# A change to a kernel

A Trainium2 kernel in raw Bass. Each change is traced through the code before it is run; then its result is given, and at the end why.

## The inputs

From the reference program:

~~~python
kernel_name = 'mk_decoder_postln_d1_seqx_r2_2adac8'
~~~

The reference program's inputs, by name, type and shape:

~~~text
x: float32 [16, 224, 512]
ctx_1024: float32 [16, 750, 512]
L0_attn_ln_gamma: float32 [512]
L0_attn_ln_beta: float32 [512]
L0_attn_w_qkv: float32 [512, 3072]
L0_attn_w_out: float32 [1024, 512]
L0_attn_log_temp: float32 [1]
L0_xattn_Wq: float32 [512, 512]
L0_xattn_bq: float32 [512]
L0_xattn_Wk: float32 [512, 512]
L0_xattn_bk: float32 [512]
L0_xattn_Wv: float32 [512, 512]
L0_xattn_bv: float32 [512]
L0_xattn_We: float32 [512, 512]
L0_xattn_be: float32 [512]
L0_ffn_ln1_weight: float32 [512]
L0_ffn_ln1_bias: float32 [512]
L0_ffn_ln2_weight: float32 [512]
L0_ffn_ln2_bias: float32 [512]
L0_ffn_qkv_weight: float32 [768, 512]
L0_ffn_proj_weight: float32 [512, 512]
L0_ffn_router_weight: float32 [512, 8]
L0_ffn_moe_w1: float32 [8, 512, 1024]
L0_ffn_moe_w2: float32 [8, 1024, 512]
~~~

## The kernel

This version passes the check below. Parts that the changes do not touch are left out, as marked.

~~~python
import math
from contextlib import ExitStack, contextmanager
import concourse.bass as bass
from concourse import mybir
F32 = mybir.dt.float32
BF16 = mybir.dt.bfloat16
I32 = mybir.dt.int32
U32 = mybir.dt.uint32
I16 = mybir.dt.int16
U8 = mybir.dt.uint8
ALU = mybir.AluOpType
ACT = mybir.ActivationFunctionType
# ... lines 13 to 17 left out
P = 128
NB, NS, D = 16, 224, 512
# ... lines 20 to 24 left out
HALF = NS // 2
NCTX, MT = 750, 6
MC = NCTX // MT
H2, DH2 = 16, 32
# ... lines 29 to 57 left out
class Chain:
    def __init__(self, eng, sem, base=0):
        self.eng, self.sem, self.base, self.n = eng, sem, base, 0
    def link(self, ins):
        ins.then_inc(self.sem, 1)
        self.n += 1
        self.eng.wait_ge(self.sem, self.base + self.n)
# ... lines 65 to 72 left out
def decoder_kernel(nc, a, out):
    V, S, G, PE = nc.vector, nc.scalar, nc.gpsimd, nc.tensor
    ctx = ExitStack()
    phase = Phases(nc)
    with ctx:
        arenas = []
        def open_arena(name, size, st):
            arenas.append((st.enter_context(nc.sbuf_tensor(name, [P, size // 4], F32)), {"low": 0, "high": size}))
            st.callback(arenas.pop)
        def own(name, shape, dt=F32, st=ctx):
            return st.enter_context(nc.sbuf_tensor(name, shape, dt))
        def sb(name, shape, dt=F32, st=ctx, side="low"):
            arena, ends = arenas[-1]
            words = -(-math.prod(shape[1:]) * SIZE[dt] // 32) * 8
            was = ends[side]
            at = was if side == "low" else was - 4 * words
            ends[side] = at + 4 * words if side == "low" else at
            now = ends[side]
            assert ends["low"] <= ends["high"], (name, ends)
            def release():
                assert ends[side] == now, f"{name} is not the last buffer"
                ends[side] = was
            st.callback(release)
            used = math.prod(shape[1:]) * SIZE[dt] // 4
            flat = arena[0:shape[0], at // 4:at // 4 + used].bitcast(dt)
            if len(shape) == 2:
                return flat
            letters = "abcd"[:len(shape) - 1]
            sizes = dict(zip(letters, shape[1:]))
            return flat.rearrange(f"p ({' '.join(letters)}) -> p {' '.join(letters)}", **sizes)
        def ps(name, shape, dt=F32, st=ctx):
            return st.enter_context(nc.psum_tensor(name, shape, dt))
# ... lines 105 to 116 left out
        ones = own("ones", [P, P])
# ... lines 118 to 128 left out
        psum = ps("psum", [P, 8, D])
# ... lines 130 to 218 left out
        def normalised(prefix, rows, stat, then=None, measured=False):
# ... lines 220 to 246 left out
        def cols(*ns):
# ... lines 248 to 475 left out
        with ExitStack() as st:
# ... lines 477 to 493 left out
            with phase("qd", "mm", "lv", "mv", "dm", "mt", "cl") as (block, (mm_done, lv_ready, moved, d_mm, max_taken, cleared)):
                @block.tensor
                def _(pe):
# ... lines 497 to 505 left out
                    def dots_of(p, b):
# ... lines 507 to 511 left out
                        for half in range(2):
                            for j in range(2):
                                at = slice(DH1 * j, DH1 * (j + 1))
                                rows = slice(b * NS + half * HALF, b * NS + (half + 1) * HALF)
# ... lines 516 to 613 left out
        with ExitStack() as st:
# ... lines 615 to 620 left out
            with phase("dq", "g0", "g1", "us", "mm", "rr", "rl", "tp", "lv", "ex", "rs", "s0", "s1") as (block, (
# ... lines 622 to 645 left out
                def _(dve):
# ... lines 647 to 650 left out
                    def below_largest(b, u, pr):
# ... lines 652 to 654 left out
                        dve.wait_ge(exp_done, n + 1)
# ... lines 656 to 672 left out
                def _(pool):
                    for n in range(NB * NP):
# ... lines 675 to 680 left out
                        G.tensor_scalar(top_g[:, n % 2, :], rm16[:, n % 2, :], col("below")[0:HALF], 1.0, ALU.add, ALU.mult).then_inc(top_ready, 1)
                @block.scalar
                def _(act):
                    act.sem_inc(exp_done, 2 * NP)
                    with act.Fori(0, NB // 2) as pair:
                        i = pair * 2
                        for u in range(2):
                            for pr in range(NP):
                                n = (i + u) * NP + pr
                                act.wait_ge(lv_ready, n + 1 + DB)
                                act.wait_ge(exp_done, n + (2 * NP - 1))
# ... lines 692 to 696 left out
                                last.then_inc(exp_done, 1)
                            act.wait_ge(exp_done, (i + u) * NP + 3 * NP)
# ... lines 699 to 739 left out
        with ExitStack() as st:
# ... lines 741 to 751 left out
            with phase("av", "l0", "l1", "sm", "ex", "ab", "tr", "at", "pv", "kp") as (block, (
# ... lines 753 to 757 left out
                def _(sp):
                    with sp.Fori(0, NB // 2) as pair:
                        for u in range(2):
                            b = pair * 2 + u
                            sp.wait_ge(exp_done, b * NP + NP)
# ... lines 763 to 768 left out
                def _(act):
# ... lines 770 to 773 left out
                    def body(b, u, first):
                        act.wait_ge(loaded[u], load_count(b, u))
                        for pr in range(NP):
                            n = b * NP + pr
                            act.wait_ge(a_ready, n + 1)
                            S.activation(e[:, pr % 2, :, :], d8[:, u, 2 * pr:2 * pr + 2, :], ACT.Exp,
                                         scale=col("minus_s_d")[0:HALF]).then_inc(exp_done, 1)
# ... lines 781 to 783 left out
                    act.sem_inc(exp_done, 2 * NP)
# ... lines 785 to 788 left out
                def _(dve):
# ... lines 790 to 794 left out
                    def body(b, u, first):
# ... lines 796 to 798 left out
                        for pr in range(NP):
                            n = b * NP + pr
                            dve.wait_ge(exp_done, n + 1 + 2 * NP)
# ... lines 802 to 815 left out
                def _(pe):
                    def values(b, u, pr):
                        n = b * NP + pr
                        pe.wait_ge(aT_ready, n + 1)
                        pe.wait_ge(kept, n + 1)
                        for j in range(2):
                            h = 2 * pr + j
                            for mt in range(2):
                                last = PE.matmul(psum[DH1 * j:DH1 * j + DH1, 4 + pr % 4, 0:NS], vb[:, u, mt, h * DH1:(h + 1) * DH1],
                                                 aT[:, pr % 2, j, mt * NS:(mt + 1) * NS], start=(mt == 0), stop=(mt == 1))
                        last.then_inc(pv_done, 1)
# ... lines 827 to 854 left out
        with ExitStack() as st:
            lv = sb("out_levels", [P, IN1 // P, LG * P], I16, st)
            with phase("ow", "lv", "oq", "mm", "ym") as (block, (levelled, oq_ready, mm_done, max_taken)):
                @block.vector
                def _(dve):
# ... lines 860 to 863 left out
                    for c in range(NCH1):
                        rows = slice(c * LG * P, (c + 1) * LG * P)
                        if c >= 1:
                            dve.wait_ge(oq_ready, c)
                        V.tensor_scalar(lv[:, :, :], oT[:, :, rows], col("off_o"), col("c_o"), ALU.add, ALU.mult).then_inc(levelled, 1)
                        dve.wait_ge(levelled, c + 1)
                        V.tensor_copy(oq[:, :, rows], lv[:, :, :]).then_inc(oq_ready, 1)
# ... lines 871 to 962 left out
        L2 = ExitStack()
        SCALE2 = 1.0 / math.sqrt(DH2)
        GH = P // DH2
        NG2 = H2 // GH
        NK = NCTX + 2
        HC = NK // 2
        TP = MT // 2
# ... lines 970 to 975 left out
        kT_h, kT_l = (own("k_T_" + n, [P, NG2, NK], F32R, L2) for n in ("high", "rest"))
        open_arena("arena_2", 96 * 1024, L2)
        We = sb("We", [P, KC, D], F32, L2)
        bias = sb("bias_qk_by_partition", [P, 2, NG2], F32, L2)
        bvT = sb("bias_v_by_partition", [P, KC], F32, L2)
        be = sb("bias_e", [HALF, D], F32, L2)
        onesb = sb("ones_bf16", [P, MC + 3], BF16, L2)
        rmx = sb("score_row_max", [HALF, 2, 2, GH], F32, L2)
        mm2 = sb("score_row_max_of_both", [HALF, 2, GH], F32, L2)
        nmx = sb("minus_row_max_two_parts", [HALF, 2, GH, DH2], BF16, L2)
        mxT = sb("minus_row_max_T", [P, NS], BF16, L2)
        x1_r = sb("x1_rows", [HALF, 2, D], F32, L2)
        y2 = sb("x1_rows_then_out_rows", [HALF, 2, 2, D], F32, L2)
        inv = sb("inverse_sums", [P, NS], F32, L2)
        o2T = sb("out_T", [P, NG2, NS], F32, L2)
        vR = sb("v_rows", [MC, 2, MT, D], F32, L2)
        ctx_r = sb("ctx_rows", [MC, MT, D], F32, L2)
        def rows_of_context(b):
            return a["ctx_1024"][bass.ds(b, 1)].rearrange("a (t p) d -> p (a t) d", p=MC)
        def rows_of_x1(b):
            return x1_d[bass.ts(b, NS), :].rearrange("(t p) d -> p t d", p=HALF)
        with ExitStack() as st:
            W = {n: sb(f"W{n}", [P, KC, D], F32, st) for n in "qkv"}
            with phase("w2", "w", "h", "z", "be", "bf", "r") as (block, (w_in, high, zeroed, be_mm, be_read, rows_in)):
                @block.sync
                def _(sp):
                    for n in "qkv":
                        sp.dma_start(W[n][:, :, :], a["L0_xattn_W" + n].rearrange("(k p) n -> p k n", p=P)).then_inc(w_in, 16)
                    sp.dma_start(We[:, :, :], a["L0_xattn_We"].rearrange("(k p) n -> p k n", p=P)).then_inc(w_in, 16)
# ... lines 1005 to 1007 left out
                    sp.dma_start(be[:, :], a["L0_xattn_be"].partition_broadcast(HALF)).then_inc(w_in, 16)
                    sp.dma_start(ctx_r[:, :, :], rows_of_context(0)).then_inc(rows_in, 16)
                    sp.dma_start(x1_r[:, :, :], rows_of_x1(0)).then_inc(rows_in, 16)
                    for u in range(2):
                        sp.dma_start(y2[:, u, :, :], rows_of_x1(u)).then_inc(rows_in, 16)
# ... lines 1013 to 1025 left out
                def _(dve):
# ... lines 1027 to 1029 left out
                    V.tensor_tensor(be[:, :], psum[0:HALF, 0, :], be[:, :], ALU.add)
                    for i, n in enumerate("qkv"):
                        dve.wait_ge(high, i + 1)
                        V.tensor_tensor(Wl[n][:, :, :], W[n][:, :, :], Wh[n][:, :, :].bitcast(F32), ALU.subtract)
        prob = sb("exps_by_key", [MC, TP, GH, 2 * NS], F32, L2)
        ROUNDS, ADDS = 2, 4
        some_exps = sb("exps_added_over_tiles_0_to_3_and_4_to_5", [MC, ROUNDS, GH, NS], F32, L2)
        C, Q, K, VV, O, M = "ctx", "q", "k", "v", "out", "max"
# ... lines 1038 to 1056 stand in the diff
            if unit[0] == M or unit in OF_THIS_BATCH:
                return True
            return not first if unit[0] == O else not last
        def batch_of(unit, b_before, b, b_next):
            if unit[0] == M or unit in OF_THIS_BATCH:
# ... lines 1062 to 1078 stand in the diff
                s_mm, exp_done, paired, sum_mm, av_mm, attended, o_mm, o_read, dch, r2_out)):
            y_in = (y_in0, y_in1)
            def loop(eng, first, body, final):
                first()
                body(0, 0, True, False)
# ... lines 1084 to 1087 left out
            def y_count(b, u):
                return b * 8 + (16 if u == 0 else 8)
# ... lines 1090 to 1094 left out
            def ctx_places(k, ctx_to, x_to):
# ... lines 1096 to 1100 left out
                return [(x_to[:, :, (k - MT) * HALF:(k - MT + 1) * HALF], slice(0, HALF))]
# ... lines 1102 to 1104 left out
            def _(sp):
                def load_rows(b):
                    sp.wait_ge(c_mm, b * NC2)
                    fence(sp)
                    sp.dma_start(ctx_r[:, :, :], rows_of_context(b)).then_inc(ctx_in, 16)
                    sp.dma_start(x1_r[:, :, :], rows_of_x1(b)).then_inc(x_in, 16)
# ... lines 1111 to 1117 stand in the diff
                    store(before, 1 - u)
                    if more:
                        load_rows(b + 2)
                    sp.wait_ge(r2_out, b * 16)
                    fence(sp)
                    load_y(b + 1, 1 - u)
                for here in (ctx_in, x_in, *y_in):
# ... lines 1125 to 1132 left out
                for b in (NB - 2, NB - 1):
                    store(b, b % 2)
                sp.wait_ge(r2_out, 16 * NB)
            @block.gpsimd
            def _(pool):
# ... lines 1138 to 1151 stand in the diff
                                        pool.wait_ge(paired, n * ADDS + (ADDS + 1 + s))
                                        G.tensor_tensor(some_exps[:, 0, :, :], some_exps[:, 0, :, :], prob[:, 1, :, s * NS:(s + 1) * NS],
                                                        ALU.add).then_inc(paired, 1)
            @block.tensor
            def _(pe):
                def three(to, wh, wl, xh, xl):
                    for k in range(KC):
                        PE.matmul(to, wh(k), xh(k), start=(k == 0), stop=False)
                        PE.matmul(to, wh(k), xl(k), start=False, stop=False)
                        last = PE.matmul(to, wl(k), xh(k), start=False, stop=(k == KC - 1))
                    return last
                def unit(kind, i, at, b, u):
                    if kind == M:
                        pe.wait_ge(nmx_ready, b * NG2 + (i + 1))
                        for half in range(2):
                            last = PE.transpose(psum[:, at, :].bitcast(BF16)[:, half * HALF:(half + 1) * HALF],
                                                nmx[:, half, :, :].rearrange("p j d -> p (j d)"), identb[0:HALF, 0:HALF])
                        last.then_inc(t_mm, 1)
                    elif kind == C:
                        if i == 0:
                            pe.wait_ge(ctx_in, b * 16 + 16)
                        if i == MT:
                            pe.wait_ge(x_in, b * 16 + 16)
                        n = MC if i < MT else HALF
                        to = ctx_psum(i, at)
                        for c in range(KC):
                            rows = ctx_r[:, i, c * P:(c + 1) * P] if i < MT else x1_r[:, i - MT, c * P:(c + 1) * P]
                            last = PE.transpose(to[:, c, :], rows, ident[0:n, 0:n])
                        last.then_inc(c_mm, 1)
                    elif kind == Q:
                        pe.wait_ge(c_rest, b * NC2 + NC2)
                        cols = slice(i * P, (i + 1) * P)
                        three(psum[:, at, 0:NS], lambda k: Wh["q"][:, k, cols], lambda k: Wl["q"][:, k, cols],
                              lambda k: x1T_h[:, k, :], lambda k: x1T_l[:, k, :]).then_inc(q_mm, 1)
                    elif kind == K:
                        pe.wait_ge(c_rest, b * NC2 + (MT if i % 2 else -(-HC // MC)))
                        cols = slice(i // 2 * P, (i // 2 + 1) * P)
                        keys = slice((i % 2) * HC, (i % 2 + 1) * HC)
                        three(psum[:, at, 0:HC], lambda k: Wh["k"][:, k, cols], lambda k: Wl["k"][:, k, cols],
                              lambda k: ctxT_h[:, k, keys], lambda k: ctxT_l[:, k, keys]).then_inc(k_mm, 1)
                    elif kind == VV:
                        pe.wait_ge(c_rest, b * NC2 + (i // 2 + 1))
                        keys, cols = slice(i // 2 * MC, (i // 2 + 1) * MC), slice(i % 2 * DV2, (i % 2 + 1) * DV2)
                        three(psum[0:MC, at, 0:DV2], lambda k: ctxT_h[:, k, keys], lambda k: ctxT_l[:, k, keys],
# ... lines 1196 to 1203 stand in the diff
                        pe.wait_ge(t_moved, b * NG2 + (i + 1))
                    elif kind == C:
                        pe.wait_ge(c_rest, b * NC2 + (i + 1))
                    elif kind == Q:
                        pe.wait_ge(q_moved, b * NG2 + (i + 1))
                    elif kind == K:
                        pe.wait_ge(k_moved, b * (2 * NG2) + (i + 1))
# ... lines 1211 to 1217 stand in the diff
                        return
                    earlier, back = earlier_in_bank(what, first, last)
                    if earlier is not None and back:
                        emptied(*earlier, batch_of(earlier, None, b_before, b))
                    elif earlier is not None:
                        emptied(*earlier, batch_of(earlier, b_before, b, b_next))
                    unit(kind, i, bank(what), batch_of(what, b_before, b, b_next), u)
                def row_max(g, i):
                    half, c = i // 2, i % 2
                    for n, (q_, k_) in enumerate(((qT_h, kT_h), (qT_h, kT_l), (qT_l, kT_h))):
                        for j in range(GH):
                            rows = slice(DH2 * j, DH2 * (j + 1))
                            last = PE.matmul(psum[0:HALF, j, 0:HC], q_[rows, g, half * HALF:(half + 1) * HALF], k_[rows, g, c * HC:(c + 1) * HC],
                                             start=(n == 0), stop=(n == 2))
                    last.then_inc(r_mm, 1)
                def scores(g, t):
                    for s in range(2):
                        keys = slice((2 * t + s) * MC, (2 * t + s + 1) * MC)
                        for n, (k_, q_) in enumerate(((kT_h, qT_h), (kT_h, qT_l), (kT_l, qT_h))):
                            for j in range(GH):
                                rows = slice(DH2 * j, DH2 * (j + 1))
                                PE.matmul(psum[0:MC, j, s * NS:(s + 1) * NS], k_[rows, g, keys], q_[rows, g, :], start=(s == 0 and n == 0), stop=False)
                    for s in range(2):
                        for j in range(GH):
                            rows = slice(DH2 * j, DH2 * (j + 1))
                            last = PE.matmul(psum[0:MC, j, s * NS:(s + 1) * NS], onesb[rows, 0:MC], mxT[rows, :], start=False, stop=(s == 1))
                    last.then_inc(s_mm, 1)
                def values(u, g, t):
                    for s in range(2):
# ... lines 1247 to 1259 stand in the diff
                    b_next, b_before = b + 1, b - 1 if not first else None
                    for g in range(NG2):
                        n = b * NG2 + g
                        more = not (last and g == NG2 - 1)
                        g_r = (g + 1) % NG2
                        def slot(i):
                            for what in WINDOWS[g][i]:
                                dense(what, b, b_next, b_before, u, first, last)
                        def next_max(i):
                            if not more:
# ... lines 1270 to 1274 left out
                            else:
                                pe.wait_ge(exp_done, n * TP + i)
                            row_max(g_r, i)
                        def next_scores(t):
                            if more:
                                pe.wait_ge(r_free, n * 4 + (4 + t + 1))
                            elif t == 0:
                                pe.wait_ge(r_free, n * 4 + 4)
                            else:
                                pe.wait_ge(exp_done, n * TP + t)
# ... lines 1285 to 1315 stand in the diff
                    for i in range(4):
                        if i >= 1:
# ... lines 1318 to 1329 stand in the diff
                def unit(kind, i, at, b, u):
                    if kind == M:
                        act.wait_ge(t_mm, b * NG2 + (i + 1))
                        S.copy(mxT[:, :], psum[:, at, :].bitcast(BF16)[:, 0:NS]).then_inc(t_moved, 1)
                    elif kind == C:
                        act.wait_ge(c_mm, b * NC2 + (i + 1))
                        for place, part_of in ctx_places(i, ctxT_h, x1T_h):
                            done = S.copy(place, ctx_psum(i, at)[:, :, part_of])
                        done.then_inc(c_high, 1)
                    elif kind == Q:
                        act.wait_ge(q_mm, b * NG2 + (i + 1))
                        S.activation(qT_h[:, i, :], psum[:, at, 0:NS], ACT.Identity, bias=bias[:, 0, i:i + 1], scale=1.0).then_inc(q_high, 1)
                    elif kind == K:
                        act.wait_ge(k_mm, b * (2 * NG2) + (i + 1))
                        S.activation(k_place(kT_h, i), psum[:, at, 0:HC], ACT.Identity, bias=bias[:, 1, i // 2:i // 2 + 1], scale=1.0).then_inc(k_high, 1)
                    elif kind == VV:
                        act.wait_ge(v_mm, b * NV2 + (i + 1))
                        S.copy(vR[:, u, i // 2, i % 2 * DV2:(i % 2 + 1) * DV2], psum[0:MC, at, 0:DV2]).then_inc(v_moved, 1)
                def body(b, u, first, last):
                    for g in range(NG2):
                        n = b * NG2 + g
                        def slot(i):
                            for what in WINDOWS[g][i]:
                                if present(what, first, last):
                                    unit(*what, bank(what), batch_of(what, b - 1, b, b + 1), 1 - u)
                        unit(M, g, bank((M, g)), b, u)
                        slot(0)
                        for t in range(TP):
                            act.wait_ge(s_mm, n * TP + (t + 1))
                            act.wait_ge(av_mm, n * TP + (t + 1))
# ... lines 1360 to 1369 stand in the diff
                PER = 4
                def unit(kind, i, at, b, u):
                    if kind == C:
                        dve.wait_ge(c_high, b * NC2 + (i + 1))
                        for (place, part_of), (high, _) in zip(ctx_places(i, ctxT_l, x1T_l), ctx_places(i, ctxT_h, x1T_h)):
                            done = V.tensor_tensor(place, ctx_psum(i, at)[:, :, part_of], high.bitcast(F32), ALU.subtract)
                        done.then_inc(c_rest, 1)
                    elif kind == Q:
                        dve.wait_ge(q_high, b * NG2 + (i + 1))
                        V.scalar_tensor_tensor(qT_l[:, i, :], psum[:, at, 0:NS], bias[:, 0, i:i + 1], qT_h[:, i, :].bitcast(F32),
                                               ALU.add, ALU.subtract).then_inc(q_moved, 1)
                    elif kind == K:
                        dve.wait_ge(k_high, b * (2 * NG2) + (i + 1))
                        V.scalar_tensor_tensor(k_place(kT_l, i), psum[:, at, 0:HC], bias[:, 1, i // 2:i // 2 + 1], k_place(kT_h, i).bitcast(F32),
                                               ALU.add, ALU.subtract).then_inc(k_moved, 1)
# ... lines 1385 to 1392 stand in the diff
                def combine(m, ch):
                    dve.wait_ge(r_free, m * 4 + 4)
                    ch.link(V.tensor_tensor(mm2[:, :, :], rmx[:, :, 0, :], rmx[:, :, 1, :], ALU.max))
                    ch.link(V.tensor_scalar(nmx[:, :, :, 0], mm2[:, :, :], -1.0, None, ALU.mult))
# ... lines 1397 to 1443 stand in the diff
        open_arena("arena_3", ARENA_3, L3)
        NJ = P // NB
        H3, KV, DH3 = 16, 4, 32
        SCALE3 = 1.0 / math.sqrt(DH3)
# ... lines 1448 to 1459 left out
        QR = P // KV
# ... lines 1461 to 1470 left out
        with ExitStack() as st:
# ... lines 1472 to 1508 left out
            with phase("a3", "w", "pr", "wb", "w2", "io", "pp", "wm", "wv", *[f"x{i}" for i in range(RING)], "ln", "xm", "xv", "qm", "qv", "km", "kv", "vm", "vv",
# ... lines 1510 to 1527 left out
                def bank(*u):
                    return psum[:, 4 + place[u] % 4, :]
# ... lines 1530 to 1548 left out
                def _(pool):
                    G.iota(ids[:, 0, :], [[0, P]], base=0, channel_multiplier=1)
                    G.iota(ids[:, 1, :], [[1, P]], base=0, channel_multiplier=0).then_inc(iota_done, 1)
# ... lines 1552 to 1555 left out
                    for g in range(NG3):
                        for t in range(LG):
                            pool.wait_ge(o_read, g * LG + (t + 1))
                            G.tensor_tensor(xr[:, g % RING, t, :], xr[:, g % RING, t, :], raw[:, t, :], ALU.add).then_inc(base_done, 1)
                @block.tensor
                def _(pe):
                    def emptied(kind, g, i):
                        if kind == "W":
                            pe.wait_ge(w_moved, i + 1)
                        elif kind == "X":
                            pe.wait_ge(xt_moved, g * LG + (i + 1))
                        elif kind == "Q":
                            pe.wait_ge(q_moved, g * QH + (i + 1))
                        elif kind == "K":
                            pe.wait_ge(k_moved, g + 1)
                        elif kind == "V":
                            pe.wait_ge(v_moved, g + 1)
                        elif kind == "R":
                            pe.wait_ge(r_moved, g * LG + (i + 1))
                        elif kind == "L":
                            pe.wait_ge(l_moved, g + 1)
                        else:
                            pe.wait_ge(o_read, g * LG + (i + 1))
# ... lines 1579 to 1581 left out
                    def weights(n):
                        bank_free("W", 0, n)
                        to = bank("W", 0, n)
# ... lines 1585 to 1618 left out
                    def scores(g):
# ... lines 1620 to 1623 left out
                        for t in range(LG):
                            for r in range(4):
                                for c in range(KV):
                                    rows = slice(t * P + r * QR, t * P + (r + 1) * QR)
# ... lines 1628 to 1630 left out
                    def values(g):
                        pe.wait_ge(et_ready, g + 1)
                        pe.wait_ge(v_moved, g + 1)
                        for t in range(LG):
                            for c in range(KV):
                                for r in range(4):
                                    keys = slice(r * QR, (r + 1) * QR)
                                    d = slice(c * DH3, (c + 1) * DH3)
                                    at = (c * LG + t) * P
                                    last = PE.matmul(psum[d, r, t * P:(t + 1) * P], v3[keys, g % 2, t, d], score[keys, at:at + P], start=True, stop=True)
                        last.then_inc(av_mm, 1)
# ... lines 1642 to 1655 left out
                    def out(g):
                        for t in range(LG):
# ... lines 1658 to 1661 left out
                            last.then_inc(o_mm, 1)
# ... lines 1663 to 1677 left out
                def _(act):
# ... lines 1679 to 1700 left out
                    def project(g):
                        for t in range(LG):
# ... lines 1703 to 1705 left out
                            S.copy(lnT[:, :, t * P:(t + 1) * P], bank("X", g, t).rearrange("p (k n) -> p k n", k=KC)).then_inc(xt_moved, 1)
                    def queries_keys_values(g):
                        for j in range(QH):
# ... lines 1709 to 1711 left out
                            S.copy(q3[:, j, :], bank("Q", g, j)).then_inc(q_moved, 1)
                        act.wait_ge(k_mm, g + 1)
                        S.copy(k3[:, :], bank("K", g, 0)).then_inc(k_moved, 1)
# ... lines 1715 to 1717 left out
                        S.copy(v3[:, g % 2, :, :], bank("V", g, 0).rearrange("p (t n) -> p t n", t=LG)).then_inc(v_moved, 1)
                    def exps(g):
                        act.wait_ge(s_ready, g + 1)
                        S.activation(expo, expo, ACT.Exp).then_inc(exp_done, 1)
                    def attended(g):
                        act.wait_ge(av_mm, g + 1)
                        if g >= 1:
                            act.wait_ge(o_mm, g * LG)
# ... lines 1726 to 1728 left out
                    def route(g):
                        for t in range(LG):
# ... lines 1731 to 1733 left out
                            S.copy(xT2[:, t, :, :], bank("R", g, t).rearrange("p (k n) -> p k n", k=KC)).then_inc(r_moved, 1)
                        act.wait_ge(l_mm, g + 1)
                        S.copy(logit[:, g * LG:(g + 1) * LG, :], bank("L", g, 0)[:, 0:LG * E].rearrange("p (t e) -> p t e", t=LG)).then_inc(l_moved, 1)
# ... lines 1737 to 1757 left out
                def _(dve):
# ... lines 1759 to 1798 left out
                    def normed(g):
# ... lines 1800 to 1810 left out
                        V.tensor_tensor(lnx[:, :, :], lnx[:, :, :], wb1[:, 1, :].unsqueeze(1).broadcast_to([P, LG, D]), ALU.add).then_inc(ln_ready, 1)
                    def shifted(g):
# ... lines 1813 to 1818 left out
                        rows = expo.rearrange("p (x k) -> p x k", k=QR)
                        ch.link(V.tensor_reduce(mx3[:, :], rows, axis=AX.X, op=ALU.max))
                        V.tensor_tensor(rows, rows, mx3[:, :].unsqueeze(2).broadcast_to([P, LG * H3, QR]), ALU.subtract).then_inc(s_ready, 1)
                    def probabilities(g):
                        dve.wait_ge(exp_done, g + 1)
                        rows = expo.rearrange("p (x k) -> p x k", k=QR)
# ... lines 1825 to 1828 left out
                    def residual(g):
                        for t in range(LG):
                            dve.wait_ge(o_mm, g * LG + (t + 1))
                            if g >= 1:
                                dve.wait_ge(base_done, (g - 1) * LG + (t + 1))
                            V.tensor_tensor(raw[:, t, :], bank("O", g, t), xr[:, g % RING, t, :], ALU.add).then_inc(o_read, 1)
# ... lines 1835 to 1893 left out
        with ExitStack() as st:
# ... lines 1895 to 1906 left out
            with phase("sl", "id", "tp", "df", "ex", "ch", "ready", "mm", "w") as (block, (
# ... lines 1908 to 1930 left out
                def _(dve):
# ... lines 1932 to 1944 left out
                    from_, to = sums_a, sums_b
                    for back in (1, 2, 4, 8, 16):
                        ch.link(V.tensor_tensor(to[:, FRONT:, :], from_[:, FRONT:, :], from_[:, FRONT - back:FRONT + TT - back, :], ALU.add))
                        from_, to = to, from_
# ... lines 1949 to 1989 left out
        with phase("mo", "w1", "w2", "h1", "h2", "r1", "r2", "g0", "g1", "tm", "th", "tr", "fm", "ge", "gh", "gr",
# ... lines 1991 to 2057 left out
            def _(pe):
# ... lines 2059 to 2074 left out
                def body(e, v, q, b, u, more):
# ... lines 2076 to 2078 left out
                    for f in range(NF):
# ... lines 2080 to 2083 left out
                        cols = slice(f * P, (f + 1) * P)
# ... lines 2085 to 2088 left out
                    for t in range(BT):
# ... lines 2090 to 2093 left out
                        rows = slice(t * P, t * P + n)
# ... lines 2095 to 2151 left out
            def _(dve):
# ... lines 2153 to 2161 left out
                def rest_x(q, b):
                    for t in range(BT):
                        dve.wait_ge(xT_high, BT * b + t + 1)
                        cols = x_cols(q, t)
# ... lines 2166 to 2279 left out
~~~

## The check

Each version is built for the chip and then run in the instruction-level simulator with its race detector on. The run must end, and the outputs must be finite and agree with the reference within bounds. A version can fail by a data race, a semaphore race, a deadlock, NaN or inf, wrong values, a read of memory that it has not written, or a refusal by the build. The simulator fills memory that was never written with NaN and refuses most reads of bytes that still belong to an earlier tile.

## Change 1, to the kernel above

~~~diff
--- before.py
+++ after.py
@@ -1038,19 +1038,25 @@
         NC2 = MT + 2
         NV2 = 2 * MT
         DV2 = D // 2
+        NO2 = 4
         WINDOWS = (
-            (((Q, 3),), ((K, 6),), ((K, 7),), ((O, 0),), ((C, 0), (C, 1)), ((O, 1),), ((C, 2), (C, 3))),
-            (((C, 4), (C, 5)), ((K, 0),), ((C, 6), (C, 7)), ((K, 1),), ((VV, 0),), ((VV, 1), (VV, 2)), ((Q, 0),)),
-            (((Q, 1),), ((K, 2),), ((VV, 3),), ((K, 3),), ((VV, 4),), ((VV, 5),), ((VV, 6),)),
-            (((Q, 2),), ((K, 4),), ((VV, 7),), ((K, 5),), ((VV, 8),), ((VV, 9), (VV, 10)), ((VV, 11),)),
+            (((K, 6),), ((K, 7),), ((Q, 3), (C, 0)), ((O, 0),), ((VV, 0), (C, 1)), ((VV, 1), (C, 2))),
+            (((VV, 2), (C, 3)), ((O, 1),), ((VV, 3), (C, 4)), ((K, 0),), ((VV, 4), (C, 5)), ((VV, 5), (C, 6))),
+            (((VV, 6), (C, 7)), ((K, 1),), ((O, 2),), ((VV, 7), (Q, 0)), ((K, 2),), ((O, 3),)),
+            (((K, 3),), ((VV, 8), (Q, 1)), ((K, 4),), ((VV, 9), (Q, 2)), ((K, 5),), ((VV, 10), (VV, 11))),
         )
+        DENSE_BANKS = (4, 5, 7)
+        NDB = len(DENSE_BANKS)
+        VALUE_BANK = 6
         OF_THIS_BATCH = ((K, 6), (K, 7), (Q, 3))
         ORDER = []
         for g in range(NG2):
+            if g in (2, 3):
+                ORDER.append(None)
             ORDER.append((M, g))
             for slot in WINDOWS[g]:
                 ORDER.extend(slot)
-        assert len(ORDER) % 2 == 0
+        assert len(ORDER) % NDB == 0
         FIRST = [(C, i) for i in range(NC2)] + [(Q, 0), (K, 0), (K, 1), (Q, 1), (K, 2), (K, 3), (Q, 2), (K, 4), (K, 5)]
         FIRST += [(VV, i) for i in range(NV2)]
         def present(unit, first, last):
@@ -1062,17 +1068,23 @@
                 return b
             return b_before if unit[0] == O else b_next
         def bank(unit):
-            return 4 + ORDER.index(unit) % 2
+            return DENSE_BANKS[ORDER.index(unit) % NDB]
         def earlier_in_bank(unit, first, last):
-            at = ORDER.index(unit) - 2
-            while at >= 0 and not present(ORDER[at], first, last):
-                at -= 2
+            at = ORDER.index(unit) - NDB
+            while at >= 0 and (ORDER[at] is None or not present(ORDER[at], first, last)):
+                at -= NDB
             if at >= 0:
                 return ORDER[at], 0
             if first:
                 return None, 0
-            at = len(ORDER) + ORDER.index(unit) - 2 - 2 * (ORDER.index(unit) // 2)
+            at += len(ORDER)
+            assert ORDER[at] is not None and ORDER[at][0] != O
             return ORDER[at], 1
+        def last_in_bank(i):
+            at = len(ORDER) - NDB + i
+            while ORDER[at] is None or not present(ORDER[at], False, True):
+                at -= NDB
+            return ORDER[at]
         with phase("x2", "c", "x", "y0", "y1", "yb", "cmm", "chi", "clo", "qmm", "qhi", "qmv", "kmm", "khi", "kmv", "vmm", "vmv", "rmm", "rfr", "nmx", "tmm", "tmv",
                    "smm", "exp", "ps", "sum", "avm", "att", "omm", "ord", "dch", "st") as (block, (
                 ctx_in, x_in, y_in0, y_in1, y_ready, c_mm, c_high, c_rest, q_mm, q_high, q_moved, k_mm, k_high, k_moved, v_mm, v_moved, r_mm, r_free, nmx_ready, t_mm, t_moved,
@@ -1111,7 +1123,7 @@
                 def load_y(b, u):
                     sp.dma_start(y2[:, u, :, :], rows_of_x1(b)).then_inc(y_in[u], 16)
                 def store(b, u):
-                    sp.wait_ge(o_read, b * 2 + 2)
+                    sp.wait_ge(o_read, b * NO2 + NO2)
                     fence(sp)
                     sp.dma_start(r2_d[bass.ts(b, NS), :].rearrange("(t p) d -> p t d", p=HALF), y2[:, u, :, :]).then_inc(r2_out, 16)
                 def body(b, before, u, more):
@@ -1138,14 +1150,15 @@
                 with pool.Fori(0, NB // 2) as pair:
                     for u in range(2):
                         b = pair * 2 + u
-                        pool.wait_ge(y_in[u], y_count(b, u))
-                        G.tensor_tensor(y2[:, u, :, :], y2[:, u, :, :], be[:, :].unsqueeze(1).broadcast_to([HALF, 2, D]), ALU.add).then_inc(y_ready, 1)
                         for g in range(NG2):
                             n = b * NG2 + g
                             for t, r in ((0, 0), (TP - 1, 1)):
                                 pool.wait_ge(exp_done, n * TP + (t + 1))
                                 pool.wait_ge(sum_mm, n * ROUNDS + (r + 1))
                                 G.tensor_tensor(some_exps[:, r, :, :], prob[:, t, :, 0:NS], prob[:, t, :, NS:2 * NS], ALU.add).then_inc(paired, 1)
+                                if g == 0 and r == 0:
+                                    pool.wait_ge(y_in[u], y_count(b, u))
+                                    G.tensor_tensor(y2[:, u, :, :], y2[:, u, :, :], be[:, :].unsqueeze(1).broadcast_to([HALF, 2, D]), ALU.add).then_inc(y_ready, 1)
                                 if r == 0:
                                     pool.wait_ge(exp_done, n * TP + 2)
                                     for s in range(2):
@@ -1196,8 +1209,9 @@
                               lambda k: Wh["v"][:, k, cols], lambda k: Wl["v"][:, k, cols]).then_inc(v_mm, 1)
                     else:
                         pe.wait_ge(attended, b * NG2 + NG2 + 2)
+                        rows, cols = slice(i // 2 * HALF, (i // 2 + 1) * HALF), slice(i % 2 * DV2, (i % 2 + 1) * DV2)
                         for g in range(NG2):
-                            last = PE.matmul(psum[0:HALF, at, :], o2T[:, g, i * HALF:(i + 1) * HALF], We[:, g, :], start=(g == 0), stop=(g == NG2 - 1))
+                            last = PE.matmul(psum[0:HALF, at, 0:DV2], o2T[:, g, rows], We[:, g, cols], start=(g == 0), stop=(g == NG2 - 1))
                         last.then_inc(o_mm, 1)
                 def emptied(kind, i, b):
                     if kind == M:
@@ -1211,7 +1225,7 @@
                     elif kind == VV:
                         pe.wait_ge(v_moved, b * NV2 + (i + 1))
                     else:
-                        pe.wait_ge(o_read, b * 2 + (i + 1))
+                        pe.wait_ge(o_read, b * NO2 + (i + 1))
                 def dense(what, b, b_next, b_before, u, first, last):
                     kind, i = what
                     if not present(what, first, last):
@@ -1247,13 +1261,13 @@
                         mt = 2 * t + s
                         for j in range(GH):
                             h = g * GH + j
-                            last = PE.matmul(psum[DH2 * j:DH2 * (j + 1), 6 + g % 2, 0:NS], vR[:, u, mt, h * DH2:(h + 1) * DH2],
+                            last = PE.matmul(psum[DH2 * j:DH2 * (j + 1), VALUE_BANK, 0:NS], vR[:, u, mt, h * DH2:(h + 1) * DH2],
                                              prob[:, t, j, s * NS:(s + 1) * NS], start=(mt == 0), stop=False)
                     last.then_inc(av_mm, 1)
                 def sums(n, g, r):
                     pe.wait_ge(paired, n * ADDS + (ADDS + 3 + r))
                     for j in range(GH):
-                        last = PE.matmul(psum[DH2 * j:DH2 * (j + 1), 6 + g % 2, NS:2 * NS], ones[0:MC, 0:DH2], some_exps[:, r, j, :],
+                        last = PE.matmul(psum[DH2 * j:DH2 * (j + 1), VALUE_BANK, NS:2 * NS], ones[0:MC, 0:DH2], some_exps[:, r, j, :],
                                          start=False, stop=(r == ROUNDS - 1))
                     last.then_inc(sum_mm, 1)
                 def body(b, u, first, last):
@@ -1285,31 +1299,30 @@
                             if t == 0:
                                 pe.wait_ge(t_moved, n + 1)
                             scores(g, t)
-                        def next_values(t):
-                            if t == 0:
-                                pe.wait_ge(attended, n + 1)
-                                if g == 0:
-                                    pe.wait_ge(v_moved, b * NV2 + NV2)
-                            pe.wait_ge(exp_done, n * TP + (t + 1))
-                            values(u, g, t)
-                            if t == TP - 1:
-                                sums(n, g, 0)
+                        def values_and_sums():
+                            pe.wait_ge(attended, n + 2)
+                            if g == 0:
+                                pe.wait_ge(v_moved, b * NV2 + NV2)
+                            for t in range(TP):
+                                pe.wait_ge(exp_done, n * TP + (t + 1))
+                                values(u, g, t)
+                            for r in range(ROUNDS):
+                                sums(n, g, r)
                         next_max(0)
                         dense((M, g), b, b_next, b_before, u, first, last)
                         slot(0)
-                        if not (first and g == 0):
-                            sums(n - 1, (g - 1) % NG2, 1)
                         for t in range(TP):
                             next_scores(t)
                             slot(2 * t + 1)
                             next_max(t + 1)
-                            slot(2 * t + 2)
-                            next_values(t)
+                            if t < TP - 1:
+                                slot(2 * t + 2)
+                        values_and_sums()
                 def first():
                     for i, (kind, j) in enumerate(FIRST):
-                        if i >= 2:
-                            emptied(*FIRST[i - 2], 0)
-                        unit(kind, j, 4 + i % 2, 0, 0)
+                        if i >= NDB:
+                            emptied(*FIRST[i - NDB], 0)
+                        unit(kind, j, DENSE_BANKS[i % NDB], 0, 0)
                     pe.wait_ge(v_moved, NV2)
                     pe.wait_ge(q_moved, NG2 - 1)
                     pe.wait_ge(k_moved, 2 * NG2 - 2)
@@ -1318,12 +1331,13 @@
                             pe.wait_ge(r_free, i)
                         row_max(0, i)
                 def final():
-                    sums(NB * NG2 - 1, NG2 - 1, 1)
-                    for i in range(2):
-                        if i == 0:
-                            pe.wait_ge(o_read, 2 * NB - 2)
-                            pe.wait_ge(t_moved, NB * NG2)
-                        unit(O, i, 4 + i, NB - 1, 1)
+                    for i in range(NO2):
+                        if i < NDB:
+                            earlier = last_in_bank(i)
+                            emptied(*earlier, batch_of(earlier, NB - 2, NB - 1, None))
+                        else:
+                            emptied(O, i - NDB, NB - 1)
+                        unit(O, i, DENSE_BANKS[i % NDB], NB - 1, 1)
                 loop(pe, first, body, final)
             @block.scalar
             def _(act):
@@ -1360,10 +1374,11 @@
                             act.wait_ge(paired, n * ADDS + (1, 3, 4)[t])
                             S.activation(prob[:, t, :, :], score_psum(MC, 2 * NS), ACT.Exp, scale=SCALE2).then_inc(exp_done, 1)
                             slot(2 * t + 1)
-                            slot(2 * t + 2)
+                            if t < TP - 1:
+                                slot(2 * t + 2)
                 def first():
                     for i, (kind, j) in enumerate(FIRST):
-                        unit(kind, j, 4 + i % 2, 0, 0)
+                        unit(kind, j, DENSE_BANKS[i % NDB], 0, 0)
                 loop(act, first, body, lambda: None)
             @block.vector
             def _(dve):
@@ -1385,8 +1400,9 @@
                     elif kind == O:
                         if i == 0:
                             dve.wait_ge(y_ready, b + 1)
-                        dve.wait_ge(o_mm, b * 2 + (i + 1))
-                        V.tensor_tensor(y2[:, u, i, :], psum[0:HALF, at, :], y2[:, u, i, :], ALU.add).then_inc(o_read, 1)
+                        dve.wait_ge(o_mm, b * NO2 + (i + 1))
+                        to = y2[:, u, i // 2, i % 2 * DV2:(i % 2 + 1) * DV2]
+                        V.tensor_tensor(to, psum[0:HALF, at, 0:DV2], to, ALU.add).then_inc(o_read, 1)
                 def reduce_max(m, i):
                     dve.wait_ge(r_mm, m * 4 + (i + 1))
                     return V.tensor_reduce(rmx[:, i // 2, i % 2, :], score_psum(HALF, HC), axis=AX.X, op=ALU.max).then_inc(r_free, 1)
@@ -1397,47 +1413,51 @@
                     V.scalar_tensor_tensor(nmx[:, :, :, 1], mm2[:, :, :], -1.0, nmx[:, :, :, 0], ALU.mult, ALU.subtract).then_inc(nmx_ready, 1)
                 def attend(n, g, ch):
                     dve.wait_ge(sum_mm, n * ROUNDS + 2 * ROUNDS)
-                    ch.link(V.reciprocal(inv[:, :], psum[:, 6 + g % 2, NS:2 * NS]))
-                    V.tensor_tensor(o2T[:, g, :], psum[:, 6 + g % 2, 0:NS], inv[:, :], ALU.mult).then_inc(attended, 1)
+                    ch.link(V.reciprocal(inv[:, :], psum[:, VALUE_BANK, NS:2 * NS]))
+                    V.tensor_tensor(o2T[:, g, :], psum[:, VALUE_BANK, 0:NS], inv[:, :], ALU.mult).then_inc(attended, 1)
                 def body(b, u, first, last):
                     for g in range(NG2):
                         n = b * NG2 + g
                         more = not (last and g == NG2 - 1)
                         ch = Chain(dve, dch, n * 3 + 2) if not first or g else Chain(dve, dch, 2)
-                        def slot(i):
-                            for what in WINDOWS[g][i]:
+                        def empty(some):
+                            for what in some:
                                 if present(what, first, last):
                                     unit(*what, bank(what), batch_of(what, b - 1, b, b + 1), 1 - u)
                         if more:
                             reduce_max(n + 1, 0)
-                        slot(0)
                         if not (first and g == 0):
                             attend(n - 1, (g - 1) % NG2, ch)
                         else:
                             dve.sem_inc(dch, 1)
+                        empty(WINDOWS[g][0])
                         ch.n, ch.base = 0, n * 3 + 3
                         for t in range(TP):
-                            slot(2 * t + 1)
+                            of_output = [what for what in WINDOWS[g][2 * t + 1] if what[0] == O]
+                            others = [what for what in WINDOWS[g][2 * t + 1] if what[0] != O]
+                            empty(of_output)
                             if more:
                                 reduce_max(n + 1, t + 1)
-                            slot(2 * t + 2)
-                        if more:
-                            combine(n + 1, ch)
+                                if t == TP - 1:
+                                    combine(n + 1, ch)
+                            empty(others)
+                            if t < TP - 1:
+                                empty(WINDOWS[g][2 * t + 2])
                 def first():
                     dve.sem_inc(av_mm, TP)
                     dve.sem_inc(sum_mm, ROUNDS)
                     dve.sem_inc(paired, ADDS)
                     dve.sem_inc(attended, 2)
                     for i, (kind, j) in enumerate(FIRST):
-                        unit(kind, j, 4 + i % 2, 0, 0)
+                        unit(kind, j, DENSE_BANKS[i % NDB], 0, 0)
                     for i in range(4):
                         reduce_max(0, i)
                     combine(0, Chain(dve, dch))
                 def final():
                     dve.wait_ge(attended, NB * NG2 + 1)
                     attend(NB * NG2 - 1, NG2 - 1, Chain(dve, dch, (NB * NG2 - 1) * 3 + 3))
-                    for i in range(2):
-                        unit(O, i, 4 + i, NB - 1, 1)
+                    for i in range(NO2):
+                        unit(O, i, DENSE_BANKS[i % NDB], NB - 1, 1)
                 loop(dve, first, body, final)
         L2.close()
         L3 = ExitStack()
~~~

### Trace

1. Hunks in order, without judgement.
   - WINDOWS is rewritten with six slots per g. The output unit O is split from 2 units into 4 (`NO2 = 4`). Dense banks go from (4, 5) to (4, 5, 7), and the value bank becomes 6 for every g. `None` pads enter ORDER.
   - `bank`, `earlier_in_bank` and the new `last_in_bank` step by 3.
   - The store waits for `b * NO2 + NO2` on `o_read`.
   - Pool's `y2 += be` moves into the g 0, r 0 place.
   - The PE O unit is narrowed to 256 columns, and `emptied` uses NO2.
   - `values` and `sums` use bank 6. They move to `values_and_sums()` at the end of each g, behind `attended` n + 2.
   - `first` and `final` rotate over three banks. ACT drops slot 6.
   - DVE does the O unit per quarter, `attend` before slot 0, O units before `reduce_max`, and `combine` at t = 2. Buffers: `y2`, `o2T`, `inv`, `prob`, `some_exps`.

2. ORDER by position: 0 M0, 1 K6, 2 K7, 3 Q3, 4 C0, 5 O0, 6 VV0, 7 C1, 8 VV1, 9 C2, 10 M1, 11 VV2, 12 C3, 13 O1, 14 VV3, 15 C4, 16 K0, 17 VV4, 18 C5, 19 VV5, 20 C6, 21 None, 22 M2, 23 VV6, 24 C7, 25 K1, 26 O2, 27 VV7, 28 Q0, 29 K2, 30 O3, 31 None, 32 M3, 33 K3, 34 VV8, 35 Q1, 36 K4, 37 VV9, 38 Q2, 39 K5, 40 VV10, 41 VV11. That is 42 entries, and 42 % 3 = 0, so the assert holds. Going backwards from positions 0, 1 and 2 lands on 39, 40 and 41, which are neither None nor O.

3. Does a unit run before its operands exist? VV0 needs C0 (4 before 6). VV2 needs C1 (7 before 11). K0 needs ceil(376/125) = 4 context tiles, C0 to C3 (12 before 16). K1 needs six (18 before 25). Q0 needs all eight (24 before 28). C0 rewrites `ctxT` after K6 and K7 have read it, because ACT's copy waits for `c_mm`, which follows them on PE; the Trainium skill says matmuls complete in program order. These dependences hold.

4. VV0 writes `vR` of the other parity in slot 4 of g 0. Could the previous batch still read it? ACT has passed `av_mm` >= n * TP + 2, and `av_mm` starts at 3, so values(n - 1, t = 0 and 1) are finished. VV0 touches mt 0, read at t = 0. Closed.

5. Value bank 6. `attended` starts at 2, and attend(n - 1) raises it to n + 2. `pe.wait_ge(attended, n + 2)` therefore holds values(n) until the bank has been read. At n = 0 the value 2 passes at once. `attend(n - 1)` waits for `sum_mm` >= 2n + 2, which is the seed 2 plus both rounds of n groups. The shared bank is ordered.

6. Chain counts. The initial combine makes `dch` 2. Attend, or the direct increment at n = 0, makes it 3n + 3. Combine adds two, giving 3n + 5 = 3(n + 1) + 2. Final uses base 63 * 3 + 3 after attend(62). The counts agree.

7. Can the new order deadlock? In slots 1, 3 and 5 PE issues scores, then the slot, then `next_max(t + 1)`. DVE empties O first, then reduces, then empties the others. For slot 5 of g 0 the earlier units are O0 and VV0; for g 1, K0 and VV4; for g 3, VV9 and Q2. All of these are emptied before the reduce that PE would reach next. No cycle shows in the printed lines.

8. Pool's moved add waits for `y_in[u]` after the first pair-add of g 0. The DVE O0 of batch b - 1 waits for `y_ready` b, reached in the previous body. The load of y for b + 1 follows the store of b - 1, which O3 in g 2 releases. Nothing circular there.

9. O now reads `o2T` at four times: `PE.matmul(psum[0:HALF, at, 0:DV2], o2T[:, g, rows], We[:, g, cols], ...)`. O belongs to `b_before`, and each quarter reads all four g of `o2T`. The buffer is `sb("out_T", [P, NG2, NS])`, a single copy with no parity. Who rewrites it while quarters remain?
   In body b at g = 0, attend(b * 4 - 1, 3) completes batch b - 1. At g = 1, `attend(n - 1, (g - 1) % NG2, ch)` is attend(4b, 0), and it writes `o2T[:, 0, :]` for batch b. The quarters are O0 in g 0 slot 3, O1 in g 1 slot 1, O2 in g 2 slot 2 and O3 in g 2 slot 5. Before the change both O units lay in g 0, ahead of that write.

10. Is O1's read ordered with attend(4b, 0)? Take b = 1, n = 5.
    - DVE: reduce_max(6, 0), then attend(4, 0) behind `sum_mm` >= 4 * 2 + 4 = 12, which PE's sums(4, 0, 1) satisfies at the end of g 0. That is before O1, so this wait gives the write no order after O1.
    - PE before O1: M1 waits for `nmx_ready` 6 (an earlier combine) and for C1's `c_rest`. VV2 waits for C1 and VV1. C3 waits for C2's `c_rest`, which DVE raises in g 0. Scores wait for `r_free` 25, raised by reduce_max(6, 0), ahead of attend on DVE. O1 waits for `attended` >= 0 * 4 + 4 + 2 = 6, met by attend(3), and for M1's `t_moved`.
    - Lines 1270 to 1274 of `next_max` are left out. They precede row_max(g_r, 0), and the printed `reduce_max(n + 1, 0)` comes before attend in any case.
    No printed wait covers `attended` = 7 before O1, and attend carries no wait on `o_mm`. The write of `o2T[:, 0, :]` by DVE and its read by PE are unordered.

11. O2 in g 2 comes after values_and_sums of n = 5, which waited for `attended` >= 7. So O2 reads g 0 of the new batch with certainty, and at its own time races attend(5, 1) on `o2T[:, 1, :]`. The later quarters would also give finite wrong rows.

12. Remaining places. `final` waits for the last present unit of each bank, and O3 waits for O0's `o_read`. The narrow O write of 256 fp32 fits one bank. `y2` slices i // 2 and i % 2 cover both halves once.

13. Ranking. The unordered read and write of `o2T` at O1 of batch 0, in body 1, comes during the run and on every schedule for a detector that goes by ordering. The wrong values at O2 and O3 would show only in the final comparison. The forecast is a data race on `o2T` between PE and DVE.

Verdict before the run: it fails with a data race (chance of passing: 4 in 100).

### Result

The version failed with a data race.

~~~text
RaceCondition: Single-core race (core 0)
WRITE(arena_2) without proper synchronization with prior op READ(arena_2) which is PE instruction #6181, but this WRITE is only synchronized with PE instructions through #6130.
Prior Instruction I-10070 :  PE Matmult wait:S[x2_att]>=6 out=[dt.float32@psum_set+2560:[[4096, 112], [1, 256]]] in=[dt.float32@arena_2_set+256:[[24576, 128], [1, 256]], dt.float32@arena_2_set+6200:[[24576, 128], [1, 112]]] start_tensor_calc=True stop_tensor_calc=False tile_size=(128, 128) tile_position=(0, 0) 
Current Instruction I-29287 : DVE TensorTensor wait:S[x2_dch]>=18 out=[dt.float32@arena_2_set+6200:[[24576, 128], [1, 224]]] in=[dt.float32@psum_set+3072:[[4096, 128], [1, 224]], dt.float32@arena_2_set+5976:[[24576, 128], [1, 224]]] op=AluOpType.mult  update:S[x2_att]++1
~~~

## Trying a fix

Steps 9 and 10 name this fault. PE #6181 is O1's first matmul in body 1, waiting `x2_att` >= 6 and reading `o2T` at word 6200. I-29287 is `attend(4, 0)`, overwriting those words. A parity copy keeps the four spread quarters in place.

~~~diff
--- before.py
+++ after.py
@@ -988,5 +988,5 @@
         y2 = sb("x1_rows_then_out_rows", [HALF, 2, 2, D], F32, L2)
         inv = sb("inverse_sums", [P, NS], F32, L2)
-        o2T = sb("out_T", [P, NG2, NS], F32, L2)
+        o2T = sb("out_T", [P, 2, NG2, NS], F32, L2)
         vR = sb("v_rows", [MC, 2, MT, D], F32, L2)
         ctx_r = sb("ctx_rows", [MC, MT, D], F32, L2)
@@ -1212,5 +1212,5 @@
                         rows, cols = slice(i // 2 * HALF, (i // 2 + 1) * HALF), slice(i % 2 * DV2, (i % 2 + 1) * DV2)
                         for g in range(NG2):
-                            last = PE.matmul(psum[0:HALF, at, 0:DV2], o2T[:, g, rows], We[:, g, cols], start=(g == 0), stop=(g == NG2 - 1))
+                            last = PE.matmul(psum[0:HALF, at, 0:DV2], o2T[:, u, g, rows], We[:, g, cols], start=(g == 0), stop=(g == NG2 - 1))
                         last.then_inc(o_mm, 1)
                 def emptied(kind, i, b):
@@ -1236,5 +1236,5 @@
                     elif earlier is not None:
                         emptied(*earlier, batch_of(earlier, b_before, b, b_next))
-                    unit(kind, i, bank(what), batch_of(what, b_before, b, b_next), u)
+                    unit(kind, i, bank(what), batch_of(what, b_before, b, b_next), 1 - u)
                 def row_max(g, i):
                     half, c = i // 2, i % 2
@@ -1412,8 +1412,8 @@
                     ch.link(V.tensor_scalar(nmx[:, :, :, 0], mm2[:, :, :], -1.0, None, ALU.mult))
                     V.scalar_tensor_tensor(nmx[:, :, :, 1], mm2[:, :, :], -1.0, nmx[:, :, :, 0], ALU.mult, ALU.subtract).then_inc(nmx_ready, 1)
-                def attend(n, g, ch):
+                def attend(n, g, ch, u):
                     dve.wait_ge(sum_mm, n * ROUNDS + 2 * ROUNDS)
                     ch.link(V.reciprocal(inv[:, :], psum[:, VALUE_BANK, NS:2 * NS]))
-                    V.tensor_tensor(o2T[:, g, :], psum[:, VALUE_BANK, 0:NS], inv[:, :], ALU.mult).then_inc(attended, 1)
+                    V.tensor_tensor(o2T[:, u, g, :], psum[:, VALUE_BANK, 0:NS], inv[:, :], ALU.mult).then_inc(attended, 1)
                 def body(b, u, first, last):
                     for g in range(NG2):
@@ -1428,5 +1428,5 @@
                             reduce_max(n + 1, 0)
                         if not (first and g == 0):
-                            attend(n - 1, (g - 1) % NG2, ch)
+                            attend(n - 1, (g - 1) % NG2, ch, u if g else 1 - u)
                         else:
                             dve.sem_inc(dch, 1)
@@ -1456,5 +1456,5 @@
                 def final():
                     dve.wait_ge(attended, NB * NG2 + 1)
-                    attend(NB * NG2 - 1, NG2 - 1, Chain(dve, dch, (NB * NG2 - 1) * 3 + 3))
+                    attend(NB * NG2 - 1, NG2 - 1, Chain(dve, dch, (NB * NG2 - 1) * 3 + 3), 1)
                     for i in range(NO2):
                         unit(O, i, DENSE_BANKS[i % NDB], NB - 1, 1)
~~~

Batch b + 1 writes the other half. Batch b + 2 reuses the first half only after `sum_mm` covers sums that follow O3 on PE. The second copy adds 896 words: the printed buffers, with `prob` and `some_exps`, end at word 24376 of 24576. The phase with `W` reaches 23352. A left-out allocation, or a second ordering fault in the rewritten schedule, remains the main risk. Chance of passing: 85 in 100.

The patched version passed the check.

The pass confirms the two-copy buffer: the race on `o2T` is gone, and no second fault, space overrun or deadlock showed in the check. The patched version was not run on a chip. The patch cures the fault and adds no wait. It gives up 896 words per partition and leaves O1 to O3 in their new windows. No hunk was tested alone, so the pass does not prove each one separately.

## Why change 1 failed

The rule comes from the message: a write must be synchronised with the prior read. Before the change both O units lay in g 0, so PE issued them ahead of the sums that attend(4b, 0) waits for, and that wait on `sum_mm` protected the single copy.

On a chip. The failing version would give wrong rows: engines run independently, and O2, issued after PE's wait for `attended` >= 7, reads the new batch's g 0 slice by the code (not run).

The trace in hindsight. The forecast was right. Step 10 decided it: it found no wait that puts attend(4, 0) after O1, and step 6's count of `dch` agrees with the wait of 18 in the message.

Step 10 met the left-out lines of `next_max`, but closed that from the printed order of `reduce_max` and attend, and the result settles the doubt. Step 11's first consequence, O2 reading new rows, was not reached by the failing run; the patched version does not have it, because there O and the attend of the new batch use opposite parities. The patched version keeps the WINDOWS and count lines examined in steps 2 to 8.

To carry over. When a change moves a buffer's readers to later groups of a software pipeline, find the next write to each slice and check that some wait, directly or through other engines, puts that write after the last read. The wait may count the read's own increment, or that of an instruction that completes after the read.
